# A change to a kernel

A Trainium2 kernel in raw Bass. Each change is traced through the code before it is run; then its result is given, and at the end why.

## The inputs

The reference program's inputs, by name, type and shape:

~~~text
x: float32 [32, 128, 128]
ctx_1024: float32 [32, 77, 128]
mask_BxS2_bk0: bool [32, 77]
L0_attn_qkv_w: float32 [384, 128]
L0_attn_qkv_b: float32 [384]
L0_attn_proj_w: float32 [128, 128]
L0_attn_proj_b: float32 [128]
L0_xattn_rms_scale: float32 [128]
L0_xattn_q_w: float32 [4, 128, 32]
L0_xattn_kv_w: float32 [2, 1, 128, 32]
L0_xattn_out_w: float32 [4, 32, 128]
L0_ffn_clip_x: float32 [1]
L0_ffn_clip_down: float32 [1]
L0_ffn_w_gate: float32 [352, 128]
L0_ffn_w_up: float32 [352, 128]
L0_ffn_w_down: float32 [128, 352]
L1_attn_Wq: float32 [128, 128]
L1_attn_bq: float32 [128]
L1_attn_Wk: float32 [128, 128]
L1_attn_bk: float32 [128]
L1_attn_Wv: float32 [128, 128]
L1_attn_bv: float32 [128]
L1_xattn_ln1_w: float32 [128]
L1_xattn_ln1_b: float32 [128]
L1_xattn_ln2_w: float32 [128]
L1_xattn_ln2_b: float32 [128]
L1_xattn_Wq: float32 [128, 1024]
L1_xattn_Wkv: float32 [128, 2048]
L1_xattn_Wo: float32 [1024, 128]
L1_ffn_attn_mask: bool [512, 512]
L1_ffn_Wg: float32 [128, 16]
L1_ffn_Wq: float32 [16, 128, 64]
L1_ffn_bq: float32 [16, 64]
L1_ffn_Wkv: float32 [16, 128, 128]
L1_ffn_bkv: float32 [16, 128]
L1_ffn_Wo: float32 [16, 64, 128]
L1_ffn_bo: float32 [128]
L1_ffn_ln_g: float32 [128]
L1_ffn_ln_b: float32 [128]
L2_attn_Wq: float32 [128, 128]
L2_attn_Wk: float32 [128, 128]
L2_attn_Wv: float32 [128, 128]
L2_attn_Wo: float32 [128, 128]
L2_attn_bo: float32 [128]
L2_xattn_Wq: float32 [128, 512]
L2_xattn_Wkv: float32 [128, 1024]
L2_xattn_null_kv: float32 [2, 64]
L2_xattn_ln_q_g: float32 [512]
L2_xattn_ln_q_b: float32 [512]
L2_xattn_ln_out_g: float32 [512]
L2_xattn_ln_out_b: float32 [512]
L2_xattn_Wout: float32 [512, 128]
L2_ffn_shared_gate: float32 [256, 128]
L2_ffn_shared_up: float32 [256, 128]
L2_ffn_shared_down: float32 [128, 256]
L2_ffn_gate_w: float32 [8, 128, 256]
L2_ffn_up_w: float32 [8, 128, 256]
L2_ffn_down_w: float32 [8, 256, 128]
L2_ffn_router_w: float32 [8, 128]
L2_ffn_routing_bias: float32 [8]
L3_attn_W_DQ: float32 [128, 32]
L3_attn_b_DQ: float32 [32]
L3_attn_W_UQ: float32 [32, 1024]
L3_attn_b_UQ: float32 [1024]
L3_attn_W_DKV: float32 [128, 32]
L3_attn_b_DKV: float32 [32]
L3_attn_W_UK: float32 [32, 1024]
L3_attn_b_UK: float32 [1024]
L3_attn_W_UV: float32 [32, 1024]
L3_attn_b_UV: float32 [1024]
L3_attn_W_QR: float32 [32, 256]
L3_attn_b_QR: float32 [256]
L3_attn_W_KR: float32 [128, 32]
L3_attn_b_KR: float32 [32]
L3_attn_W_O: float32 [1024, 128]
L3_attn_b_O: float32 [128]
L3_xattn_Wv: float32 [8, 8]
L3_xattn_Wk: float32 [8, 8]
L3_xattn_Wq: float32 [8, 8]
L3_xattn_Wo: float32 [128, 128]
L3_xattn_bo: float32 [128]
L3_ffn_router_w: float32 [8, 128]
L3_ffn_w_gate: float32 [8, 128, 256]
L3_ffn_w_up: float32 [8, 128, 256]
L3_ffn_w_down: float32 [8, 256, 128]
~~~

## The kernel

This version passes the check below. Parts that the changes do not touch are left out, as marked.

~~~python
import numpy as np
from contextlib import ExitStack
import concourse.bass as bass
import concourse.mybir as mybir
F32 = mybir.dt.float32
BF16 = mybir.dt.bfloat16
U8 = mybir.dt.uint8
U32 = mybir.dt.uint32
I32 = mybir.dt.int32
ALU = mybir.AluOpType
ACT = mybir.ActivationFunctionType
AX = mybir.AxisListType
REDUCE_MAX = bass.bass_isa.ReduceOp.max
B, S, D = 32, 128, 128
SC = 77
# ... lines 16 to 19 left out
        self.sem, self.n = scope.semaphore(name), per_step
        scope.signals.append(self)
    def wait(self, eng, t, k):
        eng.wait_ge(self.sem, t * self.n + (k + 1))
# ... lines 24 to 29 left out
        self.passed = self.semaphore("waits_passed")
        return self
    def sb(self, name, shape, dt=F32):
        return self.stack.enter_context(self.nc.sbuf_tensor(f"{self.name}_{name}", shape, dt))
    def ps(self, name, shape, dt=F32):
        return self.stack.enter_context(self.nc.psum_tensor(f"{self.name}_{name}", shape, dt))
    def semaphore(self, name):
        sem = self.nc.alloc_semaphore(f"{self.name}_{name}")
        self.sems.append(sem)
        return sem
    def counter(self, name, per_step=1):
        return Signal(self, name, per_step)
    def begin(self):
        for s in self.signals:
            self.nc.gpsimd.sem_inc(s.sem, 1)
        self.signals.clear()
        self.nc.all_engine_barrier()
# ... lines 47 to 51 left out
def settle(eng, passed):
    eng.sem_inc(passed, 1)
# ... lines 54 to 72 left out
        def _(dve):
            dve.wait_ge(made, 4)
            nc.vector.reduce_sum(c["mask8"][:, :], c["head_mask"][:, :, :], axis=AX.X)
    nc.clear_and_free_semaphores([made])
    nc.all_engine_barrier()
def normalize(nc, c, name, src, P, dstT, stages, scale=None, shift=None, token_out=None,
              loads=None):
# ... lines 80 to 82 left out
    two = len(stages) == 2
# ... lines 84 to 88 left out
        part = sc.sb("factor_parts", [P, 3, G])
# ... lines 90 to 92 left out
        ps = [sc.ps(f"tp{i}", [128, 512]) for i in range(2)]
# ... lines 94 to 129 left out
            def _(sp):
                if loads:
                    loads["dma"](sp)
# ... lines 133 to 237 left out
def attention(nc, c, name, cfg, load, before):
    with Scope(nc, name) as sc:
        b = load(sc)
        start_loads(sc, b, before)
        H, U, TK = cfg["heads"], cfg["units"], cfg["keys"]
        NB, R = 2, min(4, U)
# ... lines 244 to 247 left out
        GP = cfg["proj_groups"]
# ... lines 249 to 253 left out
        post, masked = cfg.get("post"), cfg.get("masked")
        nmax = sc.sb("neg_max", [128, H])
        sums = sc.sb("sums", [128, 2, H])
        rsum = sc.sb("rsum", [128, 2, HU])
        P_sb = sc.sb("probs", [128, R, HU, TK])
        PT_sb = sc.sb("probs_t", [128, 2, HU, KC, 128])
        OT_sb = sc.sb("heads_out_t", [128, 2, WO // 128, 128])
        Sm = sc.sb("masked_scores", [128, NB, HU, TK]) if masked else None
        S_ps = [sc.ps(f"scores{i}", [128, 512]) for i in range(NB)]
        PT_ps = sc.ps("pt", [128, 512])
        O_ps = [sc.ps(f"o{i}", [128, 512]) for i in range(2)]
        pr_ps = [sc.ps(f"proj{i}", [128, 512]) for i in range(2)]
        out_ps = sc.ps("out", [128, 512])
        tile_ready = sc.counter("tile_ready")
        projected = sc.counter("projected", GP)
        proj_copied = sc.counter("proj_copied", GP)
        posted = sc.counter("posted")
        post_part = sc.counter("post_part", 2)
        scored = sc.counter("scored", U)
        mask_part = sc.counter("mask_part", U)
        maxed = sc.counter("maxed", U)
        exped = sc.counter("exped", U)
        turned = sc.counter("turned", U)
        turned_copied = sc.counter("turned_copied", U)
        weighted = sc.counter("weighted", U)
        inverted = sc.counter("inverted", U)
        divided = sc.counter("divided", U)
        piece_copied = sc.counter("piece_copied", NP)
        out_filled = sc.counter("out_filled")
        biased = sc.counter("biased")
        added = sc.counter("added")
        loaded, nloads = b["loaded"], b["loads"]
# ... lines 286 to 309 left out
            def _(pool):
                if "bo" in b:
                    pool.wait_ge(loaded, 16 * nloads)
                def tile_copy(t, s):
                    if not isinstance(t, int) or t >= 2:
                        projected.wait_steps(pool, t - 1)
                    settle(pool, sc.passed)
                    for dst, src in b["tiles"](t, s):
                        last = nc.gpsimd.tensor_copy(dst, src)
                    last.then_inc(tile_ready.sem, 1)
                def slot(t, s, u, first, last):
                    if u == 0 and not last:
                        tile_copy(t + 1, 1 - s)
                    if u == 1 and "bo" in b:
                        settle(pool, sc.passed)
                        nc.gpsimd.tensor_tensor(c["x"][:, t, :], c["x"][:, t, :], b["bo"], ALU.add) \
                            .then_inc(biased.sem, 1)
                steps(pool, lambda: tile_copy(0, 0), slot, lambda: None)
# ... lines 328 to 342 left out
                    cfg["proj"](b, g, s, pr_ps[g % 2]).then_inc(projected.sem, 1)
# ... lines 344 to 350 left out
                    cfg["scores"](b, u, s, S_ps[u % NB]).then_inc(scored.sem, 1)
# ... lines 352 to 379 left out
                        last = nc.tensor.matmul(out_ps[:, 0:128], OT_sb[:, s, m, :], b["wo"](m),
                                                start=(m == 0), stop=(m == n - 1))
# ... lines 382 to 423 left out
                    cfg["copy"](b, g, s, pr_ps[g % 2]).then_inc(proj_copied.sem, 1)
# ... lines 425 to 499 left out
                def add(t):
                    out_filled.wait(dve, t, 1)
                    if "bo" in b:
                        biased.wait(dve, t, 1)
                    settle(dve, sc.passed)
                    xs = c["x"][:, t, :]
                    nc.vector.tensor_tensor(xs, out_ps[:, 0:128], xs, ALU.add).then_inc(added.sem, 1)
# ... lines 507 to 529 left out
def loader(nc, sc, items, name="loaded"):
    loaded = sc.semaphore(name)
# ... lines 532 to 534 left out
    return dict(loaded=loaded, loads=len(items), dma=dma)
def start_loads(sc, b, before):
    sc.begin()
    before(b)
# ... lines 539 to 542 left out
def narrow_heads(nc, c, name, TK, scale, load, before):
    J = 4
    with Scope(nc, name) as sc:
        b = load(sc)
        loaded, nloads = b["loaded"], b["loads"]
        cur = sc.sb("keys_pair", [128, 2, 2 * TK])
# ... lines 549 to 556 left out
        P = sc.sb("probs_t", [TK, 2, 4, J, 128])
        rden = sc.sb("inverse_sums", [128, 2, 128])
        OT = sc.sb("heads_out_t", [128, 2, 128])
        zeroed = sc.semaphore("zeroed")
# ... lines 561 to 575 left out
        S_ps = sc.ps("scores", [128, 2, 512])
        ST_ps = sc.ps("scores_t", [128, 4, 512])
        pr_ps = sc.ps("proj", [128, 512])
        o_ps = sc.ps("o", [128, 512])
        o_at, den_at = o_ps[:, 0:128], o_ps[:, 128:256]
        top_at, out_at = S_ps[:, 0, 0:128], S_ps[:, 1, 0:128]
# ... lines 582 to 586 left out
        v_copied = sc.counter("v_copied")
        scored = sc.counter("scored", 2)
        maxed = sc.counter("maxed", 2)
# ... lines 590 to 592 left out
        exped = sc.counter("exped")
        weighted = sc.counter("weighted")
        inverted = sc.counter("inverted")
        divided = sc.counter("divided")
        out_filled = sc.counter("out_filled")
        biased = sc.counter("biased")
        added = sc.counter("added")
        def has(t, n):
            return not isinstance(t, int) or 0 <= t + n < B
        def steps(eng, before, slot, after):
# ... lines 603 to 612 left out
        with nc.Block() as block:
# ... lines 614 to 619 left out
                    nc.gpsimd.tensor_copy(cur[:, s, :], b["keys"](g)).then_inc(pair_ready.sem, 1)
                def slot(t, i, g):
                    if i % 2 == 0 and has(t, 2):
                        pair_copy(g + 1, 1 - i // 2)
                    settle(pool, sc.passed)
                    nc.gpsimd.tensor_tensor(c["x"][:, t, :], c["x"][:, t, :], b["bo"], ALU.add).then_inc(biased.sem, 1)
                steps(pool, lambda: pair_copy(0, 0), slot, lambda: None)
            @block.tensor
            def _(pe):
# ... lines 629 to 636 left out
                    nc.tensor.matmul(pr_ps[:, 0:256], b["wq"], b["queries"](g), start=True, stop=True)
                    nc.tensor.matmul(pr_ps[:, 256:256 + 2 * TK], b["wk"], cur[:, s, :], start=True, stop=True) \
# ... lines 639 to 646 left out
                def scores(t, i, g, half):
# ... lines 648 to 659 left out
                def turn(t, s):
                    maxed.wait(pe, t, 2)
                    settle(pe, sc.passed)
                    nc.tensor.transpose(top_at, top[:, s, :, :].rearrange("p u r -> p (u r)"), c["ident"][:, :]) \
                        .then_inc(top_turned.sem, 1)
# ... lines 665 to 678 left out
                def weigh(t, i, g, half):
# ... lines 680 to 691 left out
                def output(t, s):
                    divided.wait(pe, t, 1)
                    settle(pe, sc.passed)
                    nc.tensor.matmul(out_at, OT[:, s, :], b["wo"], start=True, stop=True).then_inc(out_filled.sem, 1)
# ... lines 696 to 719 left out
                def after():
# ... lines 721 to 723 left out
                    added.wait_steps(pe, B - 1)
# ... lines 725 to 727 left out
            def _(act):
                act.wait_ge(loaded, 16 * nloads)
# ... lines 730 to 739 left out
                def exps(t, s):
                    t_scored.wait(act, t, 1)
                    if not isinstance(t, int) or t >= 2:
                        weighted.wait(act, t - 2, 1)
                    settle(act, sc.passed)
                    nc.scalar.activation(P[:, s, :, :, :].rearrange("p u j k -> p u (j k)"), ST_ps[0:TK, :, :], ACT.Exp,
                                         scale=scale).then_inc(exped.sem, 1)
                def slot(t, i, g):
                    exps(t, i % 2)
                    if i % 2 == 0 and has(t, 2):
                        q_copy(g + 1, 1 - i // 2, t)
                steps(act, lambda: q_copy(0, 0, 0), slot, lambda: None)
            @block.vector
            def _(dve):
                if "prepare_dve" in b:
                    b["prepare_dve"](dve)
                dve.wait_ge(loaded, 16 * nloads)
# ... lines 757 to 775 left out
                def v_copy(g, s, t):
                    v_projected.wait(dve, g, 1)
                    if not isinstance(t, int) or t >= 2:
                        weighted.wait(dve, t - 2, 1)
# ... lines 780 to 787 left out
                    i.then_inc(v_copied.sem, 1)
                def maxima(t, s, half):
                    scored.wait(dve, t, half + 1)
# ... lines 791 to 793 left out
                    nc.vector.tensor_reduce(top[:, s, 2 * half:2 * half + 2, 0:J],
                                            S_ps[:, :, 0:J * TK].rearrange("p a (j k) -> p a j k", j=J), AX.X, ALU.max) \
                        .then_inc(maxed.sem, 1)
                def top_copy(t, s):
                    top_turned.wait(dve, t, 1)
                    if not isinstance(t, int) or t >= 2:
# ... lines 800 to 802 left out
                def divide(t, s):
                    weighted.wait(dve, t, 1)
                    settle(dve, sc.passed)
                    nc.vector.reciprocal(rden[:, s, :], den_at).then_inc(inverted.sem, 1)
                    inverted.wait(dve, t, 1)
                    if not isinstance(t, int) or t >= 2:
                        out_filled.wait(dve, t - 2, 1)
                    settle(dve, sc.passed)
                    nc.vector.tensor_tensor(OT[:, s, :], o_at, rden[:, s, :], ALU.mult).then_inc(divided.sem, 1)
                def add(t):
                    out_filled.wait(dve, t, 1)
                    biased.wait(dve, t, 1)
                    settle(dve, sc.passed)
                    xs = c["x"][:, t, :]
                    nc.vector.tensor_tensor(xs, out_at, xs, ALU.add).then_inc(added.sem, 1)
                def slot(t, i, g):
                    if has(t, 1):
                        for half in range(2):
                            maxima(t + 1, 1 - i % 2, half)
                        top_copy(t + 1, 1 - i % 2)
                    if has(t, -2):
                        add(t - 2)
                    if has(t, -1):
                        divide(t - 1, 1 - i % 2)
                    if has(t, 2 - i % 2):
                        if i % 2 == 0:
                            k_copy(g + 1, 1 - i // 2, t)
                        else:
                            v_copy(g + 1, 1 - i // 2, t)
                def before():
                    k_copy(0, 0, 0)
                    v_copy(0, 0, 0)
                    for half in range(2):
                        maxima(0, 0, half)
                    top_copy(0, 0)
                def after():
                    divide(B - 1, 1)
                    for t in (B - 2, B - 1):
                        add(t)
                steps(dve, before, slot, after)
def l0_attention(nc, c, T, before):
    def load(sc):
        w = sc.sb("wqkv", [128, 384])
        wo = sc.sb("wo", [128, 128])
        bqk = sc.sb("bqk", [128, 2])
        bv = sc.sb("bv", [128, 2, 128])
        bo = sc.sb("bo", [128, 128])
        qb = T["L0_attn_qkv_b"]
        b = loader(nc, sc, [(w[:, :], T["L0_attn_qkv_w"]), (wo[:, :], T["L0_attn_proj_w"]),
                            (bqk[:, :], qb[0:256].rearrange("(a p) -> p a", p=128)),
                            (bv[:, 0, :], row(qb[256:384]).to_broadcast([128, 128])),
                            (bv[:, 1, :], row(qb[256:384]).to_broadcast([128, 128])),
                            (bo[:, :], row(T["L0_attn_proj_b"]).to_broadcast([128, 128]))])
        b.update(wq=w[:, 0:128], wk=w[:, 128:256], wv=w[:, 256:384], wo=wo[:, :], bo=bo[:, :],
                 bq=bqk[:, 0:1], bk=bqk[:, 1:2], bv=bv[:, :, :].rearrange("p a e -> p (a e)"),
                 queries=lambda g: c["nT"][:, bass.ds(g * 256, 256)], keys=lambda g: c["nT"][:, bass.ds(g * 256, 256)])
        return b
# ... lines 860 to 884 stand in the diff
                 (bits[:, :], T["mask_BxS2_bk0"].rearrange("(a b) k -> a (b k)", a=1).to_broadcast([128, B * SC])),
                 (wq[:, 0, :, :], qw.rearrange("n d h -> d n h"))]
        for half in range(2):
            o, i = slice(16 * half, 16 * half + 16), slice(16 - 16 * half, 32 - 16 * half)
            items.append((wq[:, 1, :, o], qw[:, :, i].rearrange("n d h -> d n h")))
            for n in range(4):
                items.append((wk[:, 1, n, o], kw[0, 0, :, i]))
# ... lines 892 to 952 stand in the diff
    KH = 103
    with Scope(nc, "l1_xattn") as sc:
        wq = sc.sb("wq", [128, 1024])
        wkv = sc.sb("wkv", [128, 2048])
        wo = sc.sb("wo", [128, 8, 128])
        cur = sc.sb("tile", [128, 2, 2 * KH])
        q = sc.sb("q_t", [128, 2, 8, 128])
        k = sc.sb("k_t", [128, 2, 8, NK])
        v = sc.sb("v", [KH, 2, 2, 1024])
        nmax = sc.sb("neg_max", [128, 2, 2, 2])
        sums = sc.sb("sums", [128, 2, 4])
        rsum = sc.sb("rsum", [128, 4, 4])
        P = sc.sb("probs", [128, 4, 4, 2 * KH])
        PT = sc.sb("probs_t", [KH, 2, 2, 512])
        OT = sc.sb("heads_out_t", [128, 2, 8, 128])
        zeroed = sc.semaphore("zeroed")
        b = loader(nc, sc, [(wq[:, :], T["L1_xattn_Wq"]), (wkv[:, :], T["L1_xattn_Wkv"]),
                            (wo[:, :, :], T["L1_xattn_Wo"].rearrange("(m p) d -> p m d", p=128))])
        loaded, nloads = b["loaded"], b["loads"]
        def prepare_pool(pool):
            nc.gpsimd.memset(cur[:, :, NK:2 * KH], 0.0)
            nc.gpsimd.memset(P[:, :, :, NK:2 * KH], 0.0).then_inc(zeroed, 1)
        b["prepare_pool"] = prepare_pool
        start_loads(sc, b, before)
        S_ps = sc.ps("scores", [128, 2, 2, 512])
        PT_ps = sc.ps("pt", [128, 512])
        O_ps = sc.ps("o", [128, 512])
        pr_ps = sc.ps("proj", [128, 2, 512])
        tile_ready = sc.counter("tile_ready")
# ... lines 982 to 984 left out
        v_copied = sc.counter("v_copied", 4)
        scored = sc.counter("scored", 4)
        maxed = sc.counter("maxed", 4)
        exped = sc.counter("exped", 4)
        inverted = sc.counter("inverted", 4)
        divided = sc.counter("divided", 4)
        turned = sc.counter("turned", 8)
        turned_copied = sc.counter("turned_copied", 8)
        weighted = sc.counter("weighted", 4)
        o_copied = sc.counter("o_copied", 4)
        out_filled = sc.counter("out_filled")
        added = sc.counter("added")
        def earlier(t, s, u, lag):
            n = u - lag
            back = -(n // 4)
            if isinstance(t, int) and t - back < 0:
                return None
            return t - back, (s + back) % 2, n % 4
        def live(n):
            return n is not None and (not isinstance(n[0], int) or n[0] < B)
        def steps(eng, before, slot, after):
# ... lines 1006 to 1008 left out
            with eng.Fori(0, (B - 2) // 2) as it:
# ... lines 1010 to 1016 left out
        def has(t, n):
            return not isinstance(t, int) or 0 <= t + n < B
        sc.begin()
        with nc.Block() as block:
            @block.gpsimd
            def _(pool):
                def tile_copy(t, s):
                    if not isinstance(t, int) or t >= 2:
                        v_projected.wait(pool, t - 2, 4)
                    settle(pool, sc.passed)
                    nc.gpsimd.tensor_copy(cur[:, s, 0:SC], c["cT"][:, bass.ds(t * SC, SC)])
                    nc.gpsimd.tensor_copy(cur[:, s, SC:NK], c["nT"][:, bass.ds(t * 128, 128)]).then_inc(tile_ready.sem, 1)
                def divide(t, u):
                    inverted.wait(pool, t, u + 1)
                    settle(pool, sc.passed)
                    nc.gpsimd.tensor_tensor(P[:, u, :, 0:NK], P[:, u, :, 0:NK],
                                            rsum[:, u, :].unsqueeze(2).to_broadcast([128, 4, NK]), ALU.mult) \
                        .then_inc(divided.sem, 1)
                def slot(t, s, u):
                    if u == 0 and has(t, 1):
                        tile_copy(t + 1, 1 - s)
                    n = earlier(t, s, u, 1)
                    if live(n):
                        divide(n[0], n[2])
                steps(pool, lambda: tile_copy(0, 0), slot, lambda: None)
            @block.tensor
            def _(pe):
                pe.wait_ge(loaded, 16 * nloads)
                pe.wait_ge(zeroed, 1)
                def project(t, s, i):
                    bank = pr_ps[:, (i + 1 - s) % 2, :]
                    if i == 0:
                        tile_ready.wait(pe, t, 1)
                        if has(t, -1):
                            v_copied.wait(pe, t - 1, 4)
                    elif i == 1:
                        if not isinstance(t, int) or t >= 3:
                            added.wait(pe, t - 3, 1)
                        elif t >= 1:
                            v_copied.wait(pe, t - 1, 3)
                    elif i < 8:
                        qk_copied.wait(pe, t, i - 1)
                    else:
                        v_copied.wait(pe, t, i - 7)
# ... lines 1061 to 1071 left out
                    else:
                        half, kc = (i - 6) // 2, (i - 6) % 2
# ... lines 1074 to 1076 left out
                def output(t, s):
                    o_copied.wait(pe, t, 4)
                    if has(t, 2):
                        v_copied.wait(pe, t + 2, 3)
                    else:
                        v_copied.wait(pe, B - 1, 4)
                        added.wait_steps(pe, t)
# ... lines 1084 to 1087 left out
                    last.then_inc(out_filled.sem, 1)
                def scores(t, s, u):
                    qk_copied.wait(pe, t, 3 + u)
                    n = earlier(t, s, u, 2)
                    if n:
                        exped.wait(pe, n[0], n[2] + 1)
# ... lines 1094 to 1099 left out
                    last.then_inc(scored.sem, 1)
                def turn(t, u, pair):
                    if pair == 0:
                        divided.wait(pe, t, u + 1)
# ... lines 1104 to 1113 left out
                def weigh(t, s, u):
# ... lines 1115 to 1155 left out
            def _(act):
                act.wait_ge(loaded, 16 * nloads)
                def qk_copy(t, s, i):
# ... lines 1159 to 1162 left out
                    bank = pr_ps[:, (i + 1 - s) % 2, :]
                    if i < 2:
                        last = nc.scalar.activation(q[:, s, 4 * i:4 * i + 4, :].rearrange("p m k -> p (m k)"), bank, ACT.Copy,
                                                    scale=float(HD) ** -0.5)
# ... lines 1167 to 1171 left out
                def exps(t, u, jj):
# ... lines 1173 to 1177 left out
                    for eo in range(2):
                        hh = 2 * jj + eo
                        last = nc.scalar.activation(P[:, u, hh, 0:NK], S_ps[:, u % 2, eo, jj * NK:(jj + 1) * NK], ACT.Exp,
                                                    bias=nmax[:, u % 2, eo, jj:jj + 1],
                                                    accum_out=sums[:, u % 2, hh:hh + 1])
# ... lines 1183 to 1200 left out
            def _(dve):
                def v_copy(t, s, i):
                    half, kc = (i - 6) // 2, (i - 6) % 2
# ... lines 1204 to 1209 left out
                def maxima(t, u):
                    scored.wait(dve, t, u + 1)
                    settle(dve, sc.passed)
                    nc.vector.tensor_reduce(nmax[:, u % 2, :, :], S_ps[:, u % 2, :, 0:2 * NK]
                                            .rearrange("p e (j k) -> p e j k", j=2), AX.X, ALU.max, negate=True) \
                        .then_inc(maxed.sem, 1)
                def invert(t, u):
                    exped.wait(dve, t, u + 1)
                    settle(dve, sc.passed)
                    nc.vector.reciprocal(rsum[:, u, :], sums[:, u % 2, :]).then_inc(inverted.sem, 1)
                def copy_turned(t, u, pair):
# ... lines 1221 to 1226 left out
                def o_copy(t, s, u):
# ... lines 1228 to 1234 left out
                def add(t, s):
                    out_filled.wait(dve, t, 1)
                    settle(dve, sc.passed)
                    xs = c["x"][:, t, :]
                    nc.vector.tensor_tensor(xs, pr_ps[:, 1 - s, 0:128], xs, ALU.add).then_inc(added.sem, 1)
# ... lines 1240 to 1263 left out
def l3_attention(nc, c, T, before):
    H, DK, DC = 8, 128, 32
    DB = DC + 1
    KR = 64
    scale = float(DK + DC) ** -0.5
    with Scope(nc, "l3_prep") as pre:
# ... lines 1270 to 1276 left out
        filled, loaded = pre.semaphore("filled"), pre.semaphore("loaded")
        with Scope(nc, "l3_fold") as sc:
            ups = sc.sb("w_up", [DB, 3, H * DK])
            turned_w = sc.sb("w_up_t", [128, 3, H, DB])
            wo = sc.sb("wo", [128, H, 128])
            bo = sc.sb("bo", [1, 128])
            bias_row = sc.sb("bias_row", [1, 128])
            turned, copied, folded = (sc.semaphore(n) for n in ("turned", "copied", "folded"))
# ... lines 1285 to 1350 left out
            kk = sc.sb("keys", [KR + 32, 2, 128])
# ... lines 1352 to 1354 left out
                        tiles=lambda t, s: [(cur[:, s, :], c["nT"][:, bass.ds(t * 128, 128)])],
# ... lines 1356 to 1358 left out
                nc.tensor.matmul(bank[0:DB, 0:128], wdq[:, :], b["cur"][:, s, :], start=True, stop=True)
                return nc.tensor.matmul(bank[0:KR + 32, 128:256], wdk[:, :], b["cur"][:, s, :], start=True, stop=True)
# ... lines 1361 to 1374 left out
        def scores(b, u, s, bank):
            for j in range(2):
                last = nc.tensor.matmul(bank[:, j * 128:(j + 1) * 128], b["qq"][:, s, 2 * u + j, :], b["kk"][:, s, :],
                                        start=True, stop=True)
            return last
        def weigh(b, h, s, bank, pts):
            r = 32 * (h % 4)
            return nc.tensor.matmul(bank[r:r + 32, (h // 4) * 128:(h // 4 + 1) * 128], b["vb"][:, s, :], pts[0],
                                    start=True, stop=True)
# ... lines 1384 to 1388 left out
def l3_cross_attention(nc, c, T, before):
    H, HD = 16, 8
    def load(sc):
        w = sc.sb("w_heads", [128, 3, 128])
        wo = sc.sb("wo", [128, 128])
# ... lines 1394 to 1396 left out
        mask_made, spread = sc.semaphore("mask_made"), sc.semaphore("weights_spread")
# ... lines 1398 to 1417 left out
        b.update(wq=w[:, 0, :], wk=w[:, 1, :], wv=w[:, 2, :], wo=wo[:, :], bo=bo[:, :], prepare_pool=prepare_pool,
                 prepare_dve=prepare_dve, prepared=(spread, 1),
                 queries=lambda g: c["nT"][:, bass.ds(g * 256, 256)], keys=lambda g: c["cT"][:, bass.ds(g * 2 * SC, 2 * SC)])
# ... lines 1421 to 1443 left out
def route_and_mix(nc, c, T, name, E, sigmoid_first, router, bias, experts, before):
    shared = len(experts) > 1
    NE = E + (1 if shared else 0)
    G, N = 4, B // 4
    with Scope(nc, name) as sc:
# ... lines 1449 to 1452 left out
        cur = sc.sb("tiles", [128, 2, 512])
# ... lines 1454 to 1466 left out
        start_loads(sc, dict(dma=dma), before)
        with Scope(nc, name + "_route") as rt:
# ... lines 1469 to 1479 left out
            index_made, values_ready, top_part, gates_ready, sig_done = (
                rt.semaphore(n) for n in ("index_made", "values_ready", "top_part", "gates_ready", "sig_done"))
# ... lines 1482 to 1484 left out
                def _(pool):
                    nc.gpsimd.iota(iota_i[:, :, :], pattern=[[0, B], [1, E]], base=0, channel_multiplier=0) \
                        .then_inc(index_made, 1)
# ... lines 1488 to 1525 left out
                        nc.vector.tensor_copy(cur[:, 0, :], c["nT"][:, bass.ds(it * 1024, 512)]) \
# ... lines 1527 to 1552 left out
        tile_ready = sc.counter("tile_ready")
# ... lines 1554 to 1557 left out
        weighted = sc.counter("weighted", NE)
        added = sc.counter("added", NE)
# ... lines 1560 to 1564 left out
        def steps(eng, body, last):
            body(0, 0, True)
            with eng.Fori(0, (N - 2) // 2) as it:
                for s in range(2):
                    body(it * 2 + 1 + s, (1 + s) % 2, False)
            body(N - 1, (N - 1) % 2, False)
            last(N - 1, (N - 1) % 2)
# ... lines 1572 to 1579 left out
                    nc.gpsimd.tensor_copy(cur[:, s, :], c["nT"][:, bass.ds(t * 512, 512)]).then_inc(tile_ready.sem, 1)
# ... lines 1581 to 1626 left out
            def _(act):
                def body(t, s, first):
                    for n in range(2 * NE):
                        hidden_done.wait(act, t, n + 1)
                        two_back(h_done, act, t, n)
                        nc.scalar.activation(SG[:, n % 2, :], gu[n % 2][0][:, :], ACT.Silu).then_inc(silu_done.sem, 1)
                steps(act, body, lambda t, s: None)
# ... lines 1634 to 1666 left out
    scale = float(D) ** -0.5
# ... lines 1668 to 1674 left out
        cur = sc.sb("tiles", [128, 2, 512])
# ... lines 1676 to 1678 left out
        Sm = sc.sb("masked", [128, 2, G, 128])
        P = sc.sb("probs", [128, 2, G, 128])
        nmax = sc.sb("neg_max", [128, 2, G])
        sums = sc.sb("sums", [128, 2, G])
# ... lines 1683 to 2262 left out
            def _(pool):
                pool.wait_ge(scaled, 1)
                nc.gpsimd.partition_all_reduce(amax[:, 0:1], mx[:, 0:1], 128, REDUCE_MAX) \
                    .then_inc(all_max, 1)
            @block.scalar
            def _(act):
                act.wait_ge(b["loaded"], 16 * b["loads"])
                nc.scalar.activation(clip[:, :], clip[:, :], ACT.Sigmoid).then_inc(clipped, 1)
# ... lines 2271 to 2386 left out
            def _(pool):
                pool.wait_ge(scaled, 3)
                nc.gpsimd.partition_all_reduce(amax[:, 1:2], mx[:, 0:1], 128, REDUCE_MAX) \
                    .then_inc(all_max, 1)
# ... lines 2391 to 2521 left out
                def _(sp):
                    sp.dma_start(rows.rearrange("(p s) d -> p s d", s=B), tok[:, :, :]).then_inc(stored, 16)
                    sp.wait_ge(stored, 16)
                @block.gpsimd
                def _(pool):
                    nc.gpsimd.iota(iota_i[:, :, :], pattern=[[0, E], [1, B]], base=0, channel_multiplier=0)
                    nc.gpsimd.iota(base_i[:, :], pattern=[[0, 1]], base=0, channel_multiplier=B).then_inc(index_made, 1)
# ... lines 2529 to 2592 left out
                def _(pool):
                    for e in range(E):
                        for k in range(CAP):
                            nc.gpsimd.indirect_dma_start(
                                out=hg[:, e, k, :], out_offset=None, in_=rows,
                                in_offset=bass.IndirectOffsetOnAxis(ap=idx[:, e, k:k + 1], axis=0)).then_inc(gathered[e // GE], 16)
# ... lines 2599 to 2671 left out
                def _(pe):
                    pe.wait_ge(summed, 4)
                    nc.tensor.transpose(s_ps[:, :], att[:, :, :].rearrange("p n e -> p (n e)"), c["ident"][:, :]) \
                        .then_inc(turned, 1)
                    pe.wait_ge(part, 4)
                    nc.tensor.transpose(p_ps[:, :], pt[:, :], c["ident"][0:64, 0:64]).then_inc(back, 1)
                @block.scalar
                def _(act):
                    act.wait_ge(part, 2)
                    nc.scalar.activation(pt[:, :], s_ps[:, :], ACT.Exp, bias=nm[:, 0:1], scale=scale,
                                         accum_out=ssum[:, 0:1]).then_inc(exped, 1)
# ... lines 2683 to 2723 left out
                def _(sp):
                    sp.wait_ge(scattered, 16 * E * CAP)
                    sp.dma_start(tok[:, :, :], rows.rearrange("(p s) d -> p s d", s=B)).then_inc(fetched, 16)
                    sp.wait_ge(fetched, 16)
# ... lines 2728 to 2799 left out
                def _(dve):
                    gain_and_add(dve, nc.vector, part[0], slice(0, 22))
                @block.gpsimd
                def _(pool):
                    gain_and_add(pool, nc.gpsimd, part[1], slice(22, B))
def program(nc, T, out, stop):
    with ExitStack() as keep:
        def sb(name, shape, dt=F32):
            return keep.enter_context(nc.sbuf_tensor(name, shape, dt))
# ... lines 2809 to 2816 left out
            def _(sp):
                sp.dma_start(c["x"][:, :, :], T["x"].rearrange("b s d -> s b d")).then_inc(inputs_in, 16)
                sp.dma_start(c["ctx"][:, :, :], T["ctx_1024"].rearrange("b s d -> s b d")).then_inc(inputs_in, 16)
                sp.wait_ge(inputs_in, 32)
# ... lines 2821 to 2836 left out
                    def _(sp):
                        b["dma"](sp)
                        sp.wait_ge(b["loaded"], 16 * b["loads"])
# ... lines 2840 to 2865 left out
            def _(sp):
                sp.dma_start(out.rearrange("b s d -> s b d"), c["x"][:, :, :]).then_inc(stored, 16)
                sp.wait_ge(stored, 16)
# ... lines 2869 to 2901 left out
~~~

## The check

Each version is built for the chip and then run in the instruction-level simulator with its race detector on. The run must end, and the outputs must be finite and agree with the reference within bounds. A version can fail by a data race, a semaphore race, a deadlock, NaN or inf, wrong values, a read of memory that it has not written, or a refusal by the build. The simulator fills memory that was never written with NaN and refuses most reads of bytes that still belong to an earlier tile.

## Change 1, to the kernel above

~~~diff
--- before.py
+++ after.py
@@ -860,25 +860,31 @@
     narrow_heads(nc, c, "l0_attn", 128, 8.0 ** -0.5, load, before)
 def l0_cross_attention(nc, c, T, before):
     H, HD = 4, 32
-    MASK_FILL, UNBOUNDED = -2.3819763e+38, 3.4028234e+38
+    MASK_FILL, ABOVE = -2.3819763e+38, 3.4028234e+38
     NQK = 128 + SC
-    def load(sc):
+    R = 4
+    with Scope(nc, "l0_xattn") as sc:
         wq = sc.sb("wq", [128, 2, 4, 32])
         wk = sc.sb("wk", [128, 2, 4, 32])
         wv = sc.sb("wv", [128, 32])
         wo = sc.sb("wo", [128, 128])
         rms = sc.sb("rms", [128, 2])
         table = sc.sb("rope", [128, 2, NQK])
-        cur = sc.sb("tile", [128, 2, NQK])
-        raw = sc.sb("raw", [128, 2, NQK])
-        turned = sc.sb("rotated", [128, 2, NQK])
+        cur = sc.sb("context_tile", [128, R, SC])
+        turned = sc.sb("rotated", [128, 2, 2, NQK])
         qk = sc.sb("qk_t", [128, 2, NQK])
-        v = sc.sb("v", [SC, 2, 32])
+        v = sc.sb("v", [SC, R, 32])
         bits = sc.sb("mask_bytes", [128, B * SC], U8)
-        keep = sc.sb("keep", [128, B * SC])
-        fill = sc.sb("fill", [128, B * SC])
+        bound = sc.sb("bound", [128, B * SC])
+        Sm = sc.sb("masked_scores", [128, 2, 4, SC])
+        nmax = sc.sb("neg_max", [128, 2, 4])
+        sums = sc.sb("sums", [128, 2, 4])
+        rsum = sc.sb("rsum", [128, 2, 4])
+        P = sc.sb("probs", [128, 2, 4, SC])
+        PT = sc.sb("probs_t", [SC, 2, 512])
+        OT = sc.sb("heads_out_t", [128, 2, 128])
         scaled = sc.semaphore("weights_scaled")
-        masks = sc.semaphore("masks_ready")
+        table_scaled = sc.semaphore("table_scaled")
         qw, kw = T["L0_xattn_q_w"], T["L0_xattn_kv_w"]
         items = [(wv[:, :], kw[1, 0]), (wo[:, :], T["L0_xattn_out_w"].rearrange("n h d -> (n h) d")),
                  (rms[:, 0:1], column(T["L0_xattn_rms_scale"])), (table[:, :, :], T["rope"]),
@@ -892,61 +898,222 @@
         for n in range(4):
             items.append((wk[:, 0, n, :], kw[0, 0]))
         b = loader(nc, sc, items)
-        def prepare_act(act):
-            nc.scalar.activation(rms[:, 1:2], rms[:, 0:1], ACT.Copy, bias=1.0).then_inc(scaled, 1)
-            act.wait_ge(scaled, 1)
-            for w in (wq[:, :, :, :], wk[:, :, :, :], wv[:, :]):
-                last = nc.scalar.activation(w, w, ACT.Copy, scale=rms[:, 1:2])
-            last.then_inc(scaled, 1)
-        def prepare_dve(dve):
-            dve.wait_ge(b["loaded"], 16 * b["loads"])
-            nc.vector.tensor_copy(keep[:, :], bits[:, :]).then_inc(masks, 1)
-            dve.wait_ge(masks, 1)
-            nc.vector.tensor_scalar(fill[:, :], keep[:, :], -MASK_FILL, MASK_FILL, ALU.mult, ALU.add)
-            nc.vector.tensor_scalar(keep[:, :], keep[:, :], UNBOUNDED, None, ALU.mult).then_inc(masks, 1)
-            dve.wait_ge(masks, 2)
-            nc.vector.tensor_tensor(fill[:, :], fill[:, :], keep[:, :], ALU.add).then_inc(masks, 1)
-            dve.wait_ge(masks, 3)
-        b.update(wq=wq, wk=wk, wv=wv, cur=cur, raw=raw, turned=turned, qk=qk, vb=v, table=table,
-                 prepare_act=prepare_act, prepare_dve=prepare_dve, prepared=(scaled, 2),
-                 tiles=lambda t, s: [(cur[:, s, 0:128], c["nT"][:, bass.ds(t * 128, 128)]),
-                                     (cur[:, s, 128:NQK], c["cT"][:, bass.ds(t * SC, SC)])],
-                 mask=lambda t: (MASK_FILL, fill[:, bass.ds(t * SC, SC)]),
-                 wo=lambda m: wo[:, :])
-        return b
-    def proj(b, g, s, bank):
-        if g == 0:
-            for i in range(2):
-                o = i * NQK
-                nc.tensor.matmul(bank[:, o:o + 128], b["wq"][:, i, :, :].rearrange("p n h -> p (n h)"),
-                                 b["cur"][:, s, 0:128], start=True, stop=True)
-                last = nc.tensor.matmul(bank[:, o + 128:o + NQK], b["wk"][:, i, :, :].rearrange("p n h -> p (n h)"),
-                                        b["cur"][:, s, 128:NQK], start=True, stop=True)
-            return last
-        return nc.tensor.matmul(bank[0:SC, 0:32], b["cur"][:, s, 128:NQK], b["wv"][:, :], start=True, stop=True)
-    def copy(b, g, s, bank):
-        if g == 0:
-            return nc.scalar.activation(b["raw"][:, :, :], bank[:, 0:2 * NQK], ACT.Copy)
-        return nc.scalar.activation(b["vb"][:, s, :], bank[0:SC, 0:32], ACT.Copy)
-    def post(dve, b, t, s, part, posted):
-        for i in range(2):
-            last = nc.vector.tensor_tensor(b["turned"][:, i, :], b["raw"][:, i, :], b["table"][:, i, :], ALU.mult)
-        last.then_inc(part.sem, 1)
-        part.wait(dve, t, 1)
-        nc.vector.tensor_tensor(b["qk"][:, s, :], b["turned"][:, 0, :], b["turned"][:, 1, :], ALU.add) \
-            .then_inc(part.sem, 1)
-        part.wait(dve, t, 2)
-        nc.vector.tensor_scalar(b["qk"][:, s, 0:128], b["qk"][:, s, 0:128], float(HD) ** -0.5, None, ALU.mult) \
-            .then_inc(posted.sem, 1)
-    def scores(b, u, s, bank):
-        r = slice(32 * u, 32 * u + 32)
-        return nc.tensor.matmul(bank[:, 0:SC], b["qk"][r, s, 0:128], b["qk"][r, s, 128:NQK], start=True, stop=True)
-    def weigh(b, h, s, bank, pts):
-        return nc.tensor.matmul(bank[32 * h:32 * h + 32, 0:128], b["vb"][:, s, :], pts[0], start=True, stop=True)
-    attention(nc, c, "l0_xattn", dict(weigh_lag=3, heads=H, units=4, keys=SC, dv=HD, proj_groups=2, weigh=weigh,
-                                      v_groups=(1,), post_slot=1, schedule=[[("p", 0)], [], [], [("p", 1), ("o", 0)]],
-                                      key_chunks=[(0, SC)], proj=proj, copy=copy, scores=scores, post=post,
-                                      masked=True, unit_heads=lambda u: [u]), load, before)
+        loaded, nloads = b["loaded"], b["loads"]
+        start_loads(sc, b, before)
+        S_ps = sc.ps("scores", [128, 4, 512])
+        PT_ps = sc.ps("pt", [128, 512])
+        o_ps = sc.ps("o", [128, 512])
+        pr_ps = sc.ps("proj", [128, 2, 512])
+        o_at, out_at = o_ps[:, 0:128], o_ps[:, 128:256]
+        tile_ready = sc.counter("tile_ready")
+        projected = sc.counter("projected")
+        rotated = sc.counter("rotated")
+        v_copied = sc.counter("v_copied")
+        posted = sc.counter("posted")
+        scored = sc.counter("scored")
+        masked = sc.counter("masked")
+        maxed = sc.counter("maxed")
+        exped = sc.counter("exped")
+        inverted = sc.counter("inverted")
+        divided = sc.counter("divided")
+        prob_turned = sc.counter("prob_turned")
+        prob_copied = sc.counter("prob_copied")
+        weighted = sc.counter("weighted")
+        o_copied = sc.counter("o_copied")
+        out_filled = sc.counter("out_filled")
+        added = sc.counter("added")
+        def has(t, n):
+            return not isinstance(t, int) or 0 <= t + n < B
+        def steps(eng, slot):
+            for t in range(-2, 4):
+                slot(t, t % 4)
+            with eng.Fori(1, B // 4 - 1) as it:
+                for i in range(4):
+                    slot(it * 4 + i, i)
+            for t in range(B - 4, B + 3):
+                slot(t, t % 4)
+        sc.begin()
+        with nc.Block() as block:
+            @block.gpsimd
+            def _(pool):
+                def tile_copy(t, r):
+                    if has(t, -R):
+                        projected.wait(pool, t - R, 1)
+                    settle(pool, sc.passed)
+                    nc.gpsimd.tensor_copy(cur[:, r, :], c["cT"][:, bass.ds(t * SC, SC)]).then_inc(tile_ready.sem, 1)
+                def join(t, s):
+                    rotated.wait(pool, t, 1)
+                    if has(t, -2):
+                        scored.wait(pool, t - 2, 1)
+                    settle(pool, sc.passed)
+                    nc.gpsimd.tensor_tensor(qk[:, s, :], turned[:, s, 0, :], turned[:, s, 1, :], ALU.add) \
+                        .then_inc(posted.sem, 1)
+                def divide(t, s):
+                    inverted.wait(pool, t, 1)
+                    settle(pool, sc.passed)
+                    nc.gpsimd.tensor_tensor(P[:, s, :, :], P[:, s, :, :],
+                                            rsum[:, s, :].unsqueeze(2).to_broadcast([128, 4, SC]), ALU.mult) \
+                        .then_inc(divided.sem, 1)
+                def slot(t, i):
+                    if has(t, 3):
+                        tile_copy(t + 3, (i + 3) % 4)
+                    if has(t, 2):
+                        join(t + 2, i % 2)
+                    if has(t, 0):
+                        divide(t, i % 2)
+                tile_copy(0, 0)
+                steps(pool, slot)
+            @block.tensor
+            def _(pe):
+                pe.wait_ge(loaded, 16 * nloads)
+                pe.wait_ge(scaled, 2)
+                def project(t, i, s):
+                    tile_ready.wait(pe, t, 1)
+                    if has(t, -2):
+                        v_copied.wait(pe, t - 2, 1)
+                    settle(pe, sc.passed)
+                    for half in range(2):
+                        o = half * NQK
+                        nc.tensor.matmul(pr_ps[:, s, o:o + 128], wq[:, half, :, :].rearrange("p n h -> p (n h)"),
+                                         c["nT"][:, bass.ds(t * 128, 128)], start=True, stop=True)
+                        nc.tensor.matmul(pr_ps[:, s, o + 128:o + NQK], wk[:, half, :, :].rearrange("p n h -> p (n h)"),
+                                         cur[:, i, :], start=True, stop=True)
+                    nc.tensor.matmul(pr_ps[0:SC, s, 2 * NQK:2 * NQK + 32], cur[:, i, :], wv[:, :], start=True, stop=True) \
+                        .then_inc(projected.sem, 1)
+                def scores(t, s):
+                    posted.wait(pe, t, 1)
+                    if has(t, -1):
+                        masked.wait(pe, t - 1, 1)
+                    settle(pe, sc.passed)
+                    for h in range(4):
+                        r = slice(32 * h, 32 * h + 32)
+                        last = nc.tensor.matmul(S_ps[:, h, 0:SC], qk[r, s, 0:128], qk[r, s, 128:NQK],
+                                                start=True, stop=True)
+                    last.then_inc(scored.sem, 1)
+                def turn(t, s):
+                    divided.wait(pe, t, 1)
+                    if has(t, -1):
+                        prob_copied.wait(pe, t - 1, 1)
+                    settle(pe, sc.passed)
+                    for h in range(4):
+                        last = nc.tensor.transpose(PT_ps[0:SC, h * 128:(h + 1) * 128], P[:, s, h, :],
+                                                   c["ident"][:, :])
+                    last.then_inc(prob_turned.sem, 1)
+                def weigh(t, i, s):
+                    prob_copied.wait(pe, t, 1)
+                    v_copied.wait(pe, t, 1)
+                    if has(t, -1):
+                        o_copied.wait(pe, t - 1, 1)
+                    if has(t, -2):
+                        added.wait(pe, t - 2, 1)
+                    settle(pe, sc.passed)
+                    for h in range(4):
+                        last = nc.tensor.matmul(o_at[32 * h:32 * h + 32, :], v[:, i, :], PT[:, s, h * 128:(h + 1) * 128],
+                                                start=True, stop=True)
+                    last.then_inc(weighted.sem, 1)
+                def output(t, s):
+                    o_copied.wait(pe, t, 1)
+                    if has(t, -1):
+                        added.wait(pe, t - 1, 1)
+                    settle(pe, sc.passed)
+                    nc.tensor.matmul(out_at, OT[:, s, :], wo[:, :], start=True, stop=True).then_inc(out_filled.sem, 1)
+                def slot(t, i):
+                    if has(t, 1):
+                        scores(t + 1, (i + 1) % 2)
+                    if has(t, 2):
+                        project(t + 2, (i + 2) % 4, i % 2)
+                    if has(t, -2):
+                        weigh(t - 2, (i + 2) % 4, i % 2)
+                    if has(t, -3):
+                        output(t - 3, (i + 1) % 2)
+                    if has(t, -1):
+                        turn(t - 1, (i + 1) % 2)
+                steps(pe, slot)
+            @block.scalar
+            def _(act):
+                act.wait_ge(loaded, 16 * nloads)
+                nc.scalar.activation(rms[:, 1:2], rms[:, 0:1], ACT.Copy, bias=1.0).then_inc(scaled, 1)
+                act.wait_ge(scaled, 1)
+                for w in (wq[:, :, :, :], wk[:, :, :, :], wv[:, :]):
+                    last = nc.scalar.activation(w, w, ACT.Copy, scale=rms[:, 1:2])
+                last.then_inc(scaled, 1)
+                def exps(t, s):
+                    maxed.wait(act, t, 1)
+                    if has(t, -2):
+                        prob_turned.wait(act, t - 2, 1)
+                    settle(act, sc.passed)
+                    for h in range(4):
+                        last = nc.scalar.activation(P[:, s, h, :], Sm[:, s, h, :], ACT.Exp,
+                                                    bias=nmax[:, s, h:h + 1], accum_out=sums[:, s, h:h + 1])
+                    last.then_inc(exped.sem, 1)
+                def slot(t, i):
+                    if has(t, 0):
+                        exps(t, i % 2)
+                steps(act, slot)
+            @block.vector
+            def _(dve):
+                dve.wait_ge(loaded, 16 * nloads)
+                nc.vector.tensor_scalar(table[:, :, 0:128], table[:, :, 0:128], float(HD) ** -0.5, None, ALU.mult)
+                nc.vector.tensor_scalar(bound[:, :], bits[:, :], ABOVE, MASK_FILL, ALU.mult, ALU.add) \
+                    .then_inc(table_scaled, 1)
+                dve.wait_ge(table_scaled, 1)
+                def rotate(t, i, s):
+                    projected.wait(dve, t, 1)
+                    if has(t, -2):
+                        posted.wait(dve, t - 2, 1)
+                    settle(dve, sc.passed)
+                    nc.vector.tensor_tensor(turned[:, s, :, :].rearrange("p a k -> p (a k)"), pr_ps[:, s, 0:2 * NQK],
+                                            table[:, :, :].rearrange("p a k -> p (a k)"), ALU.mult).then_inc(rotated.sem, 1)
+                    if has(t, -R):
+                        weighted.wait(dve, t - R, 1)
+                    settle(dve, sc.passed)
+                    nc.vector.tensor_copy(v[:, i, :], pr_ps[0:SC, s, 2 * NQK:2 * NQK + 32]).then_inc(v_copied.sem, 1)
+                def maxima(t, s):
+                    scored.wait(dve, t, 1)
+                    if has(t, -2):
+                        exped.wait(dve, t - 2, 1)
+                    settle(dve, sc.passed)
+                    nc.vector.tensor_tensor(Sm[:, s, :, :], S_ps[:, :, 0:SC],
+                                            bound[:, bass.ds(t * SC, SC)].unsqueeze(1).to_broadcast([128, 4, SC]), ALU.min).then_inc(masked.sem, 1)
+                    masked.wait(dve, t, 1)
+                    settle(dve, sc.passed)
+                    nc.vector.tensor_reduce(nmax[:, s, :], Sm[:, s, :, :], AX.X, ALU.max,
+                                            negate=True).then_inc(maxed.sem, 1)
+                def invert(t, s):
+                    exped.wait(dve, t, 1)
+                    settle(dve, sc.passed)
+                    nc.vector.reciprocal(rsum[:, s, :], sums[:, s, :]).then_inc(inverted.sem, 1)
+                def copy_turned(t, s):
+                    prob_turned.wait(dve, t, 1)
+                    if has(t, -2):
+                        weighted.wait(dve, t - 2, 1)
+                    settle(dve, sc.passed)
+                    nc.vector.tensor_copy(PT[:, s, :], PT_ps[0:SC, :]).then_inc(prob_copied.sem, 1)
+                def o_copy(t, s):
+                    weighted.wait(dve, t, 1)
+                    if has(t, -1):
+                        out_filled.wait(dve, t - 1, 1)
+                    settle(dve, sc.passed)
+                    nc.vector.tensor_copy(OT[:, s, :], o_at).then_inc(o_copied.sem, 1)
+                def add(t):
+                    out_filled.wait(dve, t, 1)
+                    settle(dve, sc.passed)
+                    xs = c["x"][:, t, :]
+                    nc.vector.tensor_tensor(xs, out_at, xs, ALU.add).then_inc(added.sem, 1)
+                def slot(t, i):
+                    if has(t, 1):
+                        maxima(t + 1, (i + 1) % 2)
+                    if has(t, 2):
+                        rotate(t + 2, (i + 2) % 4, i % 2)
+                    if has(t, -2):
+                        o_copy(t - 2, i % 2)
+                    if has(t, -3):
+                        add(t - 3)
+                    if has(t, -1):
+                        copy_turned(t - 1, (i + 1) % 2)
+                    if has(t, 0):
+                        invert(t, i % 2)
+                steps(dve, slot)
 def l1_cross_attention(nc, c, T, before):
     H, HD = 16, 64
     NK = SC + 128
~~~

### Trace

1. The hunks, in order.
   - Hunk 1: `UNBOUNDED` becomes `ABOVE`; `load(sc)` becomes the body of a `Scope`. `cur` becomes [128,4,77], `turned` [128,2,2,205], `v` [77,4,32]. `raw`, `keep` and `fill` go. `bound`, `Sm`, `nmax`, `sums`, `rsum`, `P`, `PT`, `OT` and `table_scaled` come.
   - Hunk 2: the call to `attention` and its callbacks go. New PSUM: `S_ps`, `PT_ps`, `o_ps`, `pr_ps`. There are 17 counters, a `steps` with a loop of four slots, and bodies for Pool, PE, ACT and DVE.

2. Space and shapes. `S_ps` takes 4 banks, `PT_ps` 1, `o_ps` 1 and `pr_ps` 2: 8 banks, exactly the whole of PSUM. They are allocated after `start_loads(sc, b, before)`, as in the L1 scope, so a scope inside `before` can return its banks first. In a `pr_ps` bank the columns end at 2*205+32 = 442, under 512. In SBUF, two 9856-byte masks become one, and the new arrays are a few KiB each. The sum cannot be formed from the printed lines, but growth is not evident.

3. Trip counts. The prologue runs t = -2..3. `eng.Fori(1, B // 4 - 1)` is `Fori(1, 7)`. Whether the end is exclusive follows from `Fori(0, (N - 2) // 2)` with N=8: 3 trips of 2 plus two outer bodies make 8, so it is exclusive. The loop covers t = 4..27 and the tail 28..34. In the loop t-4 >= 0 and t+3 <= 30, so `has` being always true there is right. Python gives -2 % 4 = 2, so at t=-2 `project(0, 0, 0)`, `rotate(0, 0, 0)`, `tile_copy(1, 1)` and `join(0, 0)` get the right slots. At t=-1, i=3: `scores(0, 0)`, `project(1, 1, 1)`, `tile_copy(2, 2)`. At t=34, `output(31, 1)` and `add(31)` run.

4. Preparation. ACT writes `rms[:, 1:2]`, waits `scaled` 1, scales three weights and raises `scaled` to 2. PE waits `pe.wait_ge(scaled, 2)`. The Trainium skill says ACT and DVE queues are strict FIFO; one increment on the last instruction covers its predecessors. DVE scales the query columns of `table`, builds `bound`, and waits `table_scaled` 1 before any `rotate`. Who replaces the removed scaling of `qk` by HD**-0.5? The scaled table columns 0:128 do, in both halves, and the sum is linear.

5. Mask values. Does `bits*ABOVE + MASK_FILL` overflow? For 1 it is 3.4028e38 - 2.3820e38 = 1.02e38; for 0 it is -2.382e38. `ALU.min` leaves an allowed score alone and sets a masked one to MASK_FILL. A fully masked row has `nmax` = +2.382e38 and exp(0)=1 per entry, still finite. The u8 input is converted to fp32 on the engine, so the arithmetic is fp32.

6. `cur` and `pr_ps`. `tile_copy(t)` overwrites slot t%4 after `projected.wait(pool, t - R, 1)`, whose matmul is the last reader of that slot. `project(t)` fills bank t%2 after `v_copied.wait(pe, t - 2, 1)`. In `rotate` the copy to `v` is the second reader of that bank, after the multiply on the same FIFO, so both reads are over. Five matmuls with `start=True` share a bank, each complete in itself: a later start clears bits and not data. `pr_ps[0:SC, ...]` at columns 410:442 is then read by the `v` copy, 77 partitions, as written.

7. `turned`, `qk` and `v`. `rotate(t)` waits `posted` of t-2, the last reader of `turned[:, s]`. `join(t)` waits `rotated` t and `scored` t-2, the last reader of `qk[:, s]`. `v[:, i]` is rewritten after `weighted` t-4. Pool reads only SBUF here, never PSUM, and its two arithmetic inputs were finished by other engines under a wait.

8. `S_ps`. The four score matmuls use row groups 0, 32, 64 and 96. Do different row tiles meet in one bank? The Trainium skill's PSUM page forbids that, but `S_ps[:, h, 0:SC]` gives each head a bank of its own. Reuse waits `masked` t-1, raised by the only reader of the scores. The DVE minimum has one PSUM input and one SBUF input, which is legal. The reduction then waits `masked` t, which makes the same-engine read of `Sm` safe; DVE order alone would not.

9. `Sm`, `nmax`, `sums`, `rsum`, `P`. `maxima(t)` waits `exped` t-2, the last reader of `Sm[:, s]` and `nmax[:, s]`. `exps(t)` waits `prob_turned` t-2, and `turn(t-2)` had waited `divided` t-2, which had waited `inverted` t-2; so `sums[:, s]` and `P[:, s]` are free. Can `invert(t)` overwrite `rsum[:, s]` while `divide(t-2)` reads it? `invert` waits `exped` t, behind `prob_turned` t-2, behind `divided` t-2: ordered. `divide(t)` waits `inverted` t, which stands behind `exped` t.

10. `PT_ps` and `PT`. The four transposes of [128,77] give [77,128] blocks in fp32 and fill columns 0:512, all of one bank. Reuse waits `prob_copied` t-1. `copy_turned(t)` waits `weighted` t-2 before refilling `PT[:, s]`. `weigh(t)` waits both `prob_copied` t and `v_copied` t.

11. `o_ps` holds both `o_at` and `out_at`, so PE and DVE could collide in one bank. The PE order is weigh(5), output(4), weigh(6), output(5). Could DVE run `o_copy(5)` while PE writes output(4)? `o_copy` waits `out_filled.wait(dve, t - 1, 1)`, hence output(4) is complete. Could PE run weigh(6) while DVE copies tile 5 or adds tile 4? It waits `o_copied` 5 and `added` 4. Output(5) needs `o_copied` 5 and `added` 4. The bank belongs to one engine at a time.
    Does `start=True` in output(4) spoil tile 5 in `o_at`? It clears written bits over the bank, not data, and no later matmul accumulates there. The four `weigh` matmuls write different quadrants as column tiles over the same rows, which may share a bank.
    `OT[:, s]` is rewritten by `o_copy(t)` behind `out_filled` t-1, hence behind output(t-2).

12. Deadlock. Assume every slot t-1 is finished.
    - PE slot t needs posted t+1, masked t, tile_ready t+2, v_copied t, prob_copied t-2, o_copied t-3, added t-4 and divided t-1: all from slot t-1 or earlier.
    - ACT slot t needs maxed t (DVE slot t-1) and prob_turned t-2.
    - DVE slot t needs scored t+1, projected t+2, weighted t-2, out_filled t-3 and prob_turned t-1, all from PE slot t, and exped t from ACT slot t.
    - Pool slot t needs rotated t+2 and inverted t from DVE slot t, plus projected t-1 and scored t from before.
    The order PE, ACT, DVE, Pool has no cycle. First slot: `tile_copy(0, 0)` precedes everything, so `project(0)` starts. In the tail the `has` tests drop matching halves; slot 33 runs weigh(31), output(30), o_copy(31) and add(30).

13. Semaphores. Each counter is raised by a single engine, once per tile; `begin` gives 1, so `wait(t, 1)` asks for t+2, the value after tile t. Tile 31 gives 33 for each. No wait can be met by another engine's increment. `sc.begin()` follows the counters and ends in a barrier.

14. Remaining points. `b` lacks `prepare_act`, `prepared` and `tiles`; `before(b)` is also given a dict holding only `dma` in `route_and_mix`, so it does not need them. The tensor "rotated" and the counter "rotated" form one name in two kinds of object. Whether the builder objects is not in a printed line, and the verdict does not rest on it. Every matmul reads `c["nT"]` directly, which this block never writes.

15. Weighing. No fault was found. The riskiest new access is the shared `o_ps` bank, closed by `out_filled.wait(dve, t - 1, 1)` in `o_copy` together with `added` and `o_copied` in `weigh`. What remains is the unprinted builder behaviour of step 14. The forecast is that the version passes.

Verdict before the run: it passes the check (chance of passing: 85 in 100).

### Result

The version passed the check. It also gave the right result on a Trainium2 chip.

## Why change 1 passed

A near version failed with a data race:

~~~text
PsumBankConflict: PSUM bank conflict (core 0): PE WRITE(l0_xattn_scores) and the earlier PE WRITE(l0_xattn_scores) both use PSUM bank 0, partitions 0-31, and nothing orders them: the earlier instruction is PE instruction #2406 and engine PE is only synchronized with PE instructions through #2405. PSUM collision: two Tensor Engine matmuls from different row tiles (stationary operands at SBUF partitions 0 and 64, tiling mode 32x128) write the same PSUM bank quadrant (partitions 0-127 and 0-127) without ordering. The PE array runs different row tiles of one tiling mode concurrently; on trn2 this is NRT error 1004 (PSUM_COLLISION) at 4 or more fp32 columns per matmul and silently wrong sums at 1 [cut]
~~~

From that version to this one (the hunks that bear on the fault; 4 others are left out):

~~~diff
--- before.py
+++ after.py
@@ -901,5 +901,5 @@
         loaded, nloads = b["loaded"], b["loads"]
         start_loads(sc, b, before)
-        S_ps = sc.ps("scores", [128, 2, 2, 512])
+        S_ps = sc.ps("scores", [128, 4, 512])
         PT_ps = sc.ps("pt", [128, 512])
         o_ps = sc.ps("o", [128, 512])
@@ -983,11 +983,10 @@
                 def scores(t, s):
                     posted.wait(pe, t, 1)
-                    if has(t, -2):
-                        masked.wait(pe, t - 2, 1)
+                    if has(t, -1):
+                        masked.wait(pe, t - 1, 1)
                     settle(pe, sc.passed)
                     for h in range(4):
                         r = slice(32 * h, 32 * h + 32)
-                        j = h // 2
-                        last = nc.tensor.matmul(S_ps[:, s, h % 2, j * SC:(j + 1) * SC], qk[r, s, 0:128], qk[r, s, 128:NQK],
+                        last = nc.tensor.matmul(S_ps[:, h, 0:SC], qk[r, s, 0:128], qk[r, s, 128:NQK],
                                                 start=True, stop=True)
                     last.then_inc(scored.sem, 1)
@@ -1073,13 +1074,10 @@
                         exped.wait(dve, t - 2, 1)
                     settle(dve, sc.passed)
-                    nc.vector.tensor_tensor(Sm[:, s, :, :, :],
-                                            S_ps[:, s, :, 0:2 * SC].rearrange("p e (j k) -> p e j k", j=2),
-                                            c_bound(t), ALU.min).then_inc(masked.sem, 1)
+                    nc.vector.tensor_tensor(Sm[:, s, :, :], S_ps[:, :, 0:SC],
+                                            bound[:, bass.ds(t * SC, SC)].unsqueeze(1).to_broadcast([128, 4, SC]), ALU.min).then_inc(masked.sem, 1)
                     masked.wait(dve, t, 1)
                     settle(dve, sc.passed)
-                    nc.vector.tensor_reduce(nmax[:, s, :], Sm[:, s, :, :, :].rearrange("p e j k -> p (e j) k"), AX.X, ALU.max,
+                    nc.vector.tensor_reduce(nmax[:, s, :], Sm[:, s, :, :], AX.X, ALU.max,
                                             negate=True).then_inc(maxed.sem, 1)
-                def c_bound(t):
-                    return bound[:, bass.ds(t * SC, SC)].unsqueeze(1).unsqueeze(1).to_broadcast([128, 2, 2, SC])
                 def invert(t, s):
                     exped.wait(dve, t, 1)
~~~

The change was most likely to break where the four score matmuls write PSUM. Their operands come from `qk[r, s, ...]` with `r = slice(32 * h, 32 * h + 32)`, so the heads are four row tiles. The rule is in the Trainium skill's PSUM page and again in the message: different row tiles must not write one bank at the same time. The queue order of two matmuls does not prevent this.

Here the output is `S_ps[:, h, 0:SC]` in a [128, 4, 512] tensor. Each head has its own bank, and only head h ever writes bank h.

The near version wrote `S_ps[:, s, h % 2, j * SC:(j + 1) * SC]` with `j = h // 2`. Heads 0 and 2 shared a bank in disjoint columns, and heads 1 and 3 shared another. The message names bank 0 and stationary operands at partitions 0 and 64. The pair is likely heads 0 and 2 of one tile with `s` = 0.

Four banks per tile leave no double buffer, since `pt`, `o` and `proj` take the other four. The wait therefore moved from `masked` of t-2 to `masked.wait(pe, t - 1, 1)`. It holds the next scores until DVE's `ALU.min`, the only reader of `S_ps`, has finished.

The trace in hindsight. The forecast was right, and step 8 decided it: it asked whether different row tiles meet in one bank and closed that with `S_ps[:, h, 0:SC]`. One statement is false. Step 14 says "Every matmul reads `c["nT"]` directly". Of the five matmuls in `project`, two read it; the two key matmuls and the value matmul read `cur[:, i, :]`. The scores, `weigh` and `output` matmuls read neither. Nothing depended on that sentence.

Step 14 left open the tensor and the counter both named "rotated"; the pass shows that the build accepts them. It also inferred that `before(b)` does not need the missing entries of `b`, and the pass agrees. Step 2 could not form the SBUF total; the pass shows that it fits.

To carry over. When matmuls of one tiling mode take operands from different 32-partition row groups, check that no two of those row tiles write the same PSUM bank quadrant unordered, even in disjoint columns. If giving each its own bank removes the double buffer, check that the reuse wait moves to the previous tile.
